# A change to a kernel

A Trainium2 kernel in Tile for eight cores. Each change is traced through the code before it is run; then its result is given, and at the end why.

## The inputs

From the reference program:

~~~python
kernel_name = 'mk_xattn_ffn_d1_seqx_r4_8fc46e'
~~~

The reference program's inputs, by name, type and shape, before any split over the cores:

~~~text
x: bfloat16 [16, 256, 256]
ctx_1024: bfloat16 [16, 256, 256]
L0_xattn_Wq: bfloat16 [256, 256]
L0_xattn_bq: bfloat16 [256]
L0_xattn_Wk: bfloat16 [256, 256]
L0_xattn_bk: bfloat16 [256]
L0_xattn_Wv: bfloat16 [256, 256]
L0_xattn_bv: bfloat16 [256]
L0_xattn_Wo: bfloat16 [256, 256]
L0_xattn_bo: bfloat16 [256]
L0_ffn_router_w: bfloat16 [8, 256]
L0_ffn_router_b: bfloat16 [8]
L0_ffn_expert_w: bfloat16 [8, 256, 256]
L0_ffn_expert_b: bfloat16 [8, 256]
~~~

## The kernel

This version passes the check below. Parts that the changes do not touch are left out, as marked.

~~~python
from contextlib import ExitStack
import numpy as np
import ml_dtypes
import concourse.bass as bass
import concourse.tile as tile
from concourse import mybir
from concourse.libnrt import PhysicalAddress
from concourse.replica_groups import get_dma_mask_from_physical, logical_to_physical_core_id
BF = mybir.dt.bfloat16
F32 = mybir.dt.float32
U32 = mybir.dt.uint32
A = mybir.AluOpType
F = mybir.ActivationFunctionType
X = mybir.AxisListType.X
ET = mybir.EngineType
def input_shard_spec():
    s = (("core_a", "core_b", "hbm"), None, None)
    return {"x": s, "ctx_1024": s, "L0_ffn_expert_w": s, "L0_ffn_expert_b": (s[0], None)}
def _tables():
    e = np.arange(128)
    swap = (e // 16) * 16 + (e % 16 + 8) % 16
    ident = np.eye(128, dtype=np.float32)
    perm = ident[:, swap]
    d = e % 16
    inv = 1.0 / 10000.0 ** (2.0 * (d % 8) / 16.0)
    ang = inv[:, None] * np.arange(256)[None, :]
    cos, sin = np.cos(ang), np.sin(ang) * np.where(d < 8, -1.0, 1.0)[:, None]
    par = (e // 16) % 2
    pm = np.stack([par == 0, par == 1], 1).astype(np.float32)
    c0 = np.concatenate([ident, perm], 1).astype(ml_dtypes.bfloat16)
    c1 = np.concatenate([cos, sin], 1).astype(ml_dtypes.bfloat16)
    iota = np.tile(np.arange(8, dtype=np.uint32).view(np.float32), (128, 1))
    hm = (np.arange(128)[:, None] // 16 == np.arange(8)[None, :]).astype(np.float32)
    c2 = np.concatenate([pm, iota, hm], 1)
    return c0, c1, c2
class Sched:
    LAT = {"T": 0.2, "V": 0.1, "S": 0.1, "P": 0.1, "X": 0.0}
    def __init__(self):
        self.ops, self.bank = {}, {}
        self.src = {}
        self.nfill = self.nmiss = 0
        self.avail = {}
    def source(self, name, t):
        self.src[name] = t
    def op(self, name, engs, dur, fn, deps, alloc=None, free=None, cls="G", late=False, bonus=0.0):
        alts = [(engs, dur)] if isinstance(engs, str) else engs
        assert name not in self.ops and name not in self.src, name
        self.ops[name] = dict(name=name, alts=alts, fn=fn, deps=deps, alloc=alloc, free=free, cls=cls, late=late, bonus=bonus, idx=len(self.ops))
    def run(self):
        ops, src = self.ops, self.src
        import json as _j
        for o in ops.values():
            print("\nOPS " + _j.dumps([o["name"], o["alts"], o["deps"], o["alloc"], o["free"], o["cls"], o["bonus"]]))
        print("\nSRC " + _j.dumps(src) + "\n")
        users = {}
        for o in ops.values():
            for d in o["deps"]:
                assert d in ops or d in src, (o["name"], d)
                users.setdefault(d, []).append(o["name"])
        cp = {}
        def path(n):
            if n not in cp:
                a = ops[n]["alts"][0]
                cp[n] = a[1] + self.LAT[a[0]] + max([path(m) for m in users.get(n, [])] + [ops[n]["bonus"]])
            return cp[n]
# ... lines 66 to 123 left out
        for t, _, n, e, _b in sorted(order, key=lambda r: (r[0], r[1])):
# ... lines 125 to 130 left out
def kernel(tc, ins, outs):
    nc = tc.nc
    V, S, P, T = nc.vector, nc.scalar, nc.gpsimd, nc.tensor
    c0, c1, c2 = (nc.inline_tensor(t, name=f"ktab{i}") for i, t in enumerate(_tables()))
    x, ctx, out = ins["x"], ins["ctx_1024"], outs[0]
    outv = out[:, :, :].rearrange("(r c) (q p) d -> c q p r d", c=2, p=128)
    with ExitStack() as es:
        cp = es.enter_context(tc.sbuf_pool(name="cst", bufs=1))
        wk = es.enter_context(tc.sbuf_pool(name="wk", bufs=3))
        sm = es.enter_context(tc.sbuf_pool(name="sm", bufs=3))
        pp = es.enter_context(tc.psum_pool(name="pp", bufs=1))
        def w2(name):
            return ins[name][:, :].rearrange("(g p) d -> p g d", p=128)
        def t2(ap):
            return ap.rearrange("(q p) d -> p q d", p=128)
        banks = {f"S{i}": pp.tile([128, 1024], F32, name=f"S{i}") for i in range(2)}
        banks.update({f"G{i}": pp.tile([128, 512], F32, name=f"G{i}") for i in range(4)})
        k0 = cp.tile([128, 2, 128], BF, name="k0")
        tab = cp.tile([128, 2, 256], BF, name="tab")
        kf = cp.tile([128, 18], F32, name="kf")
        xs = [cp.tile([128, 2, 256], BF, name=f"xs{b}") for b in range(2)]
        cs = [cp.tile([128, 2, 256], BF, name=f"cs{b}") for b in range(2)]
        wraw = {n: cp.tile([128, 2, 256], BF, name=f"w{n}") for n in "qkvo"}
        ball = cp.tile([2, 2, 16, 16], BF, name="ball")
        bal2 = cp.tile([128, 256], BF, name="bal2")
        ebc = cp.tile([128, 2], BF, name="ebc")
        rw = cp.tile([8, 256], BF, name="rw")
        ew = cp.tile([128, 2, 256], BF, name="ew")
        ewT = cp.tile([128, 2, 256], BF, name="ewT")
        EW = cp.tile([128, 8, 2, 256], BF, name="EW")
        recv = cp.tile([128, 4, 8, 256], BF, name="recv")
        mh = cp.tile([128, 2], F32, name="mh")
        wz = cp.tile([128, 512], BF, name="wz")
        vx = [cp.tile([128, 2, 16, 17], BF, name=f"vx{b}") for b in range(2)]
        ident, perm = k0[:, 0, :], k0[:, 1, :]
        BQ, BK = range(2)
        BV, BO, BR = range(3)
        def sel(r, n):
            return ident[:, r : r + 1].to_broadcast([128, n])
        pmask = kf[:, 0:2]
        iotau = kf[:, 2:10].bitcast(U32)
        hmask = kf[:, 10:18]
        es.enter_context(tc.manual_schedule())
        SP = nc.sync
        SP.dma_start(out=xs[0][:], in_=t2(x[0]))
        S.dma_start(out=k0[:], in_=c0[:, :].rearrange("p (a b) -> p a b", a=2))
        V.memset(wz[:], 0.0)
        SP.dma_start(out=cs[0][:], in_=t2(ctx[0]))
        P.dma_start(out=wraw["k"][:], in_=w2("L0_xattn_Wk"))
        V.memset(bal2[:], 0.0)
        V.memset(mh[:], -0.5)
        SP.dma_start(out=wraw["q"][:], in_=w2("L0_xattn_Wq"))
        S.dma_start(out=ball[BK : BK + 1, 0], in_=ins["L0_xattn_bk"][:].rearrange("(o h d) -> o h d", o=1, h=16))
        P.dma_start(out=ball[BQ : BQ + 1, 0], in_=ins["L0_xattn_bq"][:].rearrange("(o h d) -> o h d", o=1, h=16))
        SP.dma_start(out=tab[:], in_=c1[:, :].rearrange("p (a b) -> p a b", a=2))
        SP.dma_start(out=kf[:], in_=c2[:, :])
        SP.dma_start(out=wraw["v"][:], in_=w2("L0_xattn_Wv"))
        SP.dma_start(out=bal2[BV : BV + 1, :], in_=ins["L0_xattn_bv"][:].unsqueeze(0))
        SP.dma_start(out=cs[1][:], in_=t2(ctx[1]))
        SP.dma_start(out=xs[1][:], in_=t2(x[1]))
        SP.dma_start(out=ew[:], in_=ins["L0_ffn_expert_w"][0].rearrange("(c p) d -> p c d", p=128))
        SP.dma_start(out=ebc[:], in_=ins["L0_ffn_expert_b"][0].rearrange("(c p) -> p c", p=128))
        SP.dma_start(out=bal2[BO : BO + 1, :], in_=ins["L0_xattn_bo"][:].unsqueeze(0))
        SP.dma_start(out=bal2[BR : BR + 1, 0:8], in_=ins["L0_ffn_router_b"][:].unsqueeze(0))
        SP.dma_start(out=rw[:], in_=ins["L0_ffn_router_w"][:, :])
        SP.dma_start(out=wraw["o"][:], in_=w2("L0_xattn_Wo"))
        cc = es.enter_context(tc.collective(replica_groups=[list(range(8))], shared_outs=[recv[:], EW[:]], sems=5))
        def cpy(eng, o, i):
            if eng == "V":
                V.tensor_copy(o, i)
            elif eng == "S":
                S.activation(o, i, F.Copy)
            else:
                P.tensor_copy(o, i)
        def arms(engines):
            for arm in tc.SwitchCoreId(engines, n=128):
                node = arm.pa.node_id
                rank = arm.logical % 8
                base = arm.logical - rank
                yield arm, node, rank, base, logical_to_physical_core_id(base, node)
        def send():
            for arm, node, rank, base, dst in arms([ET.Pool]):
                if not rank:
                    cc.wait_entry_barrier(synchronizes=[recv[:]])
                    continue
                to = PhysicalAddress.from_phys(dst, node_id=node)
                mask = get_dma_mask_from_physical(arm.pa.phys, dst)
                for u in range(4):
                    cc.remote_dma(recv[:, u, rank, :], ys[u], remote_sem=cc.sems[u], pid=to.pnc, routing_id=to.rid, dma_engine_mask=mask)
        def collect():
            for arm, node, rank, base, dst in arms([ET.Pool, ET.SP]):
                if rank:
                    continue
                total = 0
                for r in range(1, 8):
                    src = logical_to_physical_core_id(base + r, node)
                    total += bin(get_dma_mask_from_physical(src, dst)).count("1")
                cc.wait_entry_barrier(synchronizes=[recv[:]])
                for u in range(4):
                    if u == 3:
                        SP.dma_start(out=out[0:2, :, :].rearrange("c (q p) d -> p (c q) d", p=128), in_=yall[:])
                    cc.wait_inc(cc.sems[u], total, acquire=[recv[:, u]])
                    SP.dma_start(out=outv[u // 2, u % 2][:, 1:8, :], in_=recv[:, u, 1:8, :])
        sch = Sched()
        sch.fill = lambda k: T.matmul(banks[k][:, 0:512], lhsT=wz[:, 0:128], rhs=wz[:], start=True, stop=True)
        op = sch.op
        B = sch.bank
        def fb(name):
            return banks[B[name]][:, 0:512]
        def hb(name):
            return banks[B[name]][:, 0:512].bitcast(BF)
        def sb(name, shape=(128, 2, 256)):
            return cp.tile(list(shape), BF, name=name)
        wT = {n: sb(f"{n}T", (128, 2, 2, 256)) for n in "qk"}
        bcol = cp.tile([128, 2, 2, 2], F32, name="bcol")
        def feat(t, g, rot):
            return t[:, rot, g * 128 : g * 128 + 128]
        ctxT = [sb(f"cT{b}") for b in range(2)]
# ... lines 249 to 251 left out
        qT = [sb(f"qr{b}") for b in range(2)]
        kz = [sb(f"kz{b}", (128, 2, 2, 256)) for b in range(2)]
        vT = sb("vT")
        stx = [cp.tile([128, 6], F32, name=f"st{u}") for u in range(4)]
        mvx = [cp.tile([128, 8], F32, name=f"mv{u}") for u in range(4)]
        yall = cp.tile([128, 4, 256], BF, name="yall")
        ys = [yall[:, u, :] for u in range(4)]
        VS512 = [("V", 0.33), ("S", 0.48)]
        VS256 = [("V", 0.20), ("S", 0.27)]
        for n, t in dict(x0=2.4, k0=2.9, c0=3.2, wk=3.6, bqk=3.7, wq=4.0, tab=4.4, kf=4.45, wv=5.05, bv=5.1, c1=5.85, x1=6.25, ew=6.65, bo=7.0, rw=7.4, wo=8.1).items():
            sch.source(n, t)
        ballf = ball[:].rearrange("p t h d -> p t (h d)")
        def bias_cols():
            def ext(e):
                for t in range(2):
                    P.tensor_copy(ball[:, 1, :, 8 * t : 8 * t + 8], ball[:, 0, :, 8 - 8 * t : 16 - 8 * t])
            def pe(e):
                for g in range(2):
                    for rot in range(2):
                        i = 4 * g + 2 * rot
                        T.matmul(fb("bcol")[:, i : i + 2], lhsT=feat(ballf, g, rot), rhs=ident[0:2, 0:2], start=True, stop=True)
            op("bext", "P", 0.46, ext, ["bqk"])
            op("bcol.t", "T", 0.10, pe, ["bext", "k0"], alloc="bcol")
            op("bcol", "V", 0.08, lambda e: V.tensor_copy(bcol[:].rearrange("p g t r -> p (g t r)"), fb("bcol")[:, 0:8]), ["bcol.t"], free="bcol")
        def tr4(name, src, dst, deps):
            def pe(e):
                tv = hb(name)[:, 0:512].rearrange("p (c k q) -> p c k q", c=2, k=2)
                for k in range(2):
                    for dc in range(2):
                        T.transpose(tv[:, dc, k, :], src[:, k, dc * 128 : dc * 128 + 128], ident)
            if len(dst.shape) == 4:
                def pr(e):
                    for rot in range(2):
                        tv = hb(name)[:, 512 * rot : 512 * rot + 512].rearrange("p (c k q) -> p c k q", c=2, k=2)
                        for k in range(2):
                            for dc in range(2):
                                T.transpose(tv[:, dc, k, :], src[:, k, dc * 128 : dc * 128 + 128], perm if rot else ident)
                def ev(e, rot):
                    cpy(e, dst[:, :, rot, :], hb(name)[:, 512 * rot : 512 * rot + 512].rearrange("p (c q) -> p c q", c=2))
                op(f"{name}.tt", "T", 0.52, pr, deps + ["k0"], alloc=name)
                for rot in range(2):
                    op(f"{name}{rot}", VS512, 0, lambda e, rot=rot: ev(e, rot), [f"{name}.tt"] + ([f"{name}0"] if rot else []), free=name if rot else None)
                return
            op(name + ".t", "T", 0.26, pe, deps + ["k0"], alloc=name)
            op(name, VS512, 0, lambda e: cpy(e, dst[:, :, 0:256], hb(name)[:, 0:512].rearrange("p (c q) -> p c q", c=2)), [name + ".t"], free=name)
        def xprep(b, eng):
            for q in range(2):
                u = 2 * b + q
                m = mvx[u]
                def stats(e, u=u, q=q):
                    V.bn_stats(stx[u][:], xs[b][:, q, :])
                def aggr(e, u=u, m=m):
                    V.bn_aggr(m[:, 0:2], stx[u][:])
                def rstd(e, m=m):
                    P.tensor_scalar(m[:, 2:3], m[:, 1:2], 1e-5, None, A.add)
                    P.tensor_tensor(m[:, 3:4], m[:, 2:3], mh[:, 0:1], A.pow)
                def norm(e, m=m, q=q):
                    o, i = xh[b][:, q, :], xs[b][:, q, :]
                    if eng == "V":
                        V.tensor_scalar(o, i, m[:, 0:1], m[:, 3:4], A.subtract, A.mult)
                    elif e == "S":
                        S.activation(o, i, F.Identity, bias=m[:, 5:6], scale=m[:, 3:4])
                    else:
                        (V if e == "V" else P).tensor_scalar(o, i, m[:, 3:4], m[:, 5:6], A.mult, A.add)
                def neg(e, m=m):
                    P.tensor_tensor(m[:, 6:7], m[:, 0:1], m[:, 3:4], A.mult)
                    P.tensor_scalar(m[:, 5:6], m[:, 6:7], -1.0, None, A.mult)
                op(f"bn{u}", "V", 0.34, stats, [f"x{b}"])
                op(f"ag{u}", "V", 0.08, aggr, [f"bn{u}"])
                op(f"rs{u}", "P", 0.8, rstd, [f"ag{u}"])
                if eng == "P":
                    op(f"ng{u}", "P", 0.42, neg, [f"rs{u}"])
                op(f"xh{u}", [("V", 0.26)] if eng == "V" else [("P", 0.53), ("V", 0.26), ("S", 0.49)], 0, norm, [f"rs{u}"] + ([f"ng{u}"] if eng == "P" else []))
                op(f"sd{u}", "P", 0.14, lambda e, m=m: P.tensor_tensor(m[:, 4:5], m[:, 2:3], m[:, 3:4], A.mult), [f"rs{u}"])
            tr4(f"xT{b}", xh[b], xhT[b], [f"xh{2 * b}", f"xh{2 * b + 1}"])
        def rope(name, cls, nblk, bsel, cosb, sinb, res, add, mm, deps, act):
            w = 256 // nblk
            tms = [cp.tile([128, nblk, w], BF, name=f"{name}{x}") for x in "cs"]
            view = lambda k: fb(name)[:, k * 256 : k * 256 + 256].rearrange("p (n w) -> p n w", n=nblk)
            op(name + ".p", "T", 0.44, lambda e: [mm(view(rot), rot) for rot in range(2)], deps, alloc=name, cls=cls)
            def part(rot, tb):
                for i in range(nblk):
                    g, r = bsel[i]
                    V.scalar_tensor_tensor(tms[rot][:, i, :], view(rot)[:, i, :], bcol[:, g, rot, r : r + 1], tb, A.add, A.mult)
            d = 0.40 if nblk == 1 else 0.53
            if act:
                raw = cp.tile([128, nblk, w], BF, name=f"{name}r")
                def evac(e):
                    for i in range(nblk):
                        g, r = bsel[i]
                        S.activation(raw[:, i, :], view(0)[:, i, :], F.Identity, bias=bcol[:, g, 0, r : r + 1])
                op(name + ".e", "S", 0.36 if nblk == 1 else 0.50, evac, [name + ".p", "bcol"])
                op(name + ".c", "V", 0.20, lambda e: V.tensor_tensor(tms[0][:], raw[:], cosb.unsqueeze(1).to_broadcast([128, nblk, w]), A.mult), [name + ".e", "tab"])
                op(name + ".s", "V", d, lambda e: part(1, sinb), [name + ".e", "tab"], free=name)
            else:
                op(name + ".c", "V", d, lambda e: part(0, cosb), [name + ".p", "bcol", "tab"])
                op(name + ".s", "V", d, lambda e: part(1, sinb), [name + ".c"], free=name)
            op(name, [("V", 0.2), ("P", 0.62)] if add == "VP" else [("V", 0.2)], 0,
               lambda e: (V if e == "V" else P).tensor_tensor(res, tms[0][:], tms[1][:], A.add), [name + ".c", name + ".s"])
        def k_all(b, g, add, mask, cls="G", act=False):
            name = f"K{b}{g}"
            def mm(ps, rot):
                for dc in range(2):
                    T.matmul(ps[:, 0, :], lhsT=feat(wT["k"][:, dc], g, rot), rhs=ctxT[b][:, dc, :], start=dc == 0, stop=dc == 1)
            rope(name, cls, 1, [(g, BK)], tab[:, 0, :], tab[:, 1, :], kr[b][:, g : g + 1, :], add, mm, ["Wk0", "Wk1", f"cT{b}"], act)
            def km(e, par):
                if e == "V":
                    V.tensor_scalar(kz[b][:, g, par, :], kr[b][:, g, :], pmask[:, par : par + 1], None, A.mult)
                elif e == "S":
                    S.activation(kz[b][:, g, par, :], kr[b][:, g, :], F.Copy, scale=pmask[:, par : par + 1])
                else:
                    P.tensor_scalar(kz[b][:, g, par, :], kr[b][:, g, :], pmask[:, par : par + 1], 1.0, A.mult, A.mult)
            for par in range(2):
                op(f"kz{b}{g}{par}", mask, 0.2, lambda e, par=par: km(e, par), [name, "kf"])
        def q_all(u, add, cls="G", act=False):
            b, q = divmod(u, 2)
            sl = slice(q * 128, q * 128 + 128)
            def mm(ps, rot):
                for g in range(2):
                    for dc in range(2):
                        T.matmul(ps[:, g, :], lhsT=feat(wT["q"][:, dc], g, rot), rhs=xhT[b][:, dc, sl], start=dc == 0, stop=dc == 1)
            rope(f"Q{u}", cls, 2, [(0, BQ), (1, BQ)], tab[:, 0, sl], tab[:, 1, sl], qT[b][:, :, sl], add, mm, ["Wq0", "Wq1", f"xT{b}"], act)
        def v_all(b):
            name = f"V{b}"
            def view():
                return fb(name).rearrange("p (k e) -> p k e", k=2)
            def pe(e):
                pv = view()
                for k in range(2):
                    for dc in range(2):
                        T.matmul(pv[:, k, :], lhsT=ctxT[b][:, dc, k * 128 : k * 128 + 128], rhs=vT[:, dc, :], start=dc == 0, stop=False)
                    T.matmul(pv[:, k, :], lhsT=sel(BV, 128), rhs=bal2[:], start=False, stop=True)
            op(name + ".p", "T", 0.75, pe, ["WvT", f"cT{b}", "bv"], alloc=name)
            op(name, [("V", 0.6), ("S", 0.48)], 0, lambda e: cpy(e, vx[b][:, :, :, 0:16], view().rearrange("p k (h d) -> p k h d", d=16)), [name + ".p"], free=name)
        rm = cp.tile([8, 2], F32, name="rm")
        rc = cp.tile([8, 256], BF, name="rc")
        rcT = cp.tile([128, 2, 8], BF, name="rcT")
        boT = cp.tile([128, 2], BF, name="boT")
        woX = cp.tile([128, 2, 264], BF, name="woX")
        cb = cp.tile([128, 16], F32, name="cb")
        t0 = cp.tile([128, 4, 8], F32, name="t0")
        def router():
            op("r0", "V", 0.34, lambda e: V.tensor_reduce(rm[:, 0:1], rw[:], X, A.add), ["rw"])
            op("r1", "V", 0.07, lambda e: V.tensor_scalar(rm[:, 1:2], rm[:, 0:1], 1.0 / 256.0, None, A.mult), ["r0"])
            op("r2", "V", 0.2, lambda e: V.tensor_scalar(rc[:], rw[:], rm[:, 1:2], None, A.subtract), ["r1"])
            def pe1(e):
                t = hb("RT")
                for dc in range(2):
                    T.transpose(t[:, 256 + dc * 8 : 264 + dc * 8], rc[:, dc * 128 : dc * 128 + 128], ident[0:8, 0:8])
                    T.transpose(t[:, dc * 128 : dc * 128 + 128], bal2[:, dc * 128 : dc * 128 + 128], ident)
            op("r3", "T", 0.4, pe1, ["r2", "bo", "bv", "k0"], alloc="RT")
            op("r4", "V", 0.08, lambda e: V.tensor_copy(rcT[:].rearrange("p c e -> p (c e)"), hb("RT")[:, 256:272]), ["r3"])
            op("r5", "V", 0.08, lambda e: V.tensor_copy(boT[:], hb("RT")[:, 0:256].rearrange("p (c e) -> p c e", c=2)[:, :, BO]), ["r3", "r4"], free="RT")
            def pe2(e):
                ps = fb("RP")
                for dc in range(2):
                    for oc in range(2):
                        T.matmul(ps[:, dc * 8 : dc * 8 + 8], lhsT=wraw["o"][:, oc, dc * 128 : dc * 128 + 128], rhs=rcT[:, oc, :], start=oc == 0, stop=oc == 1)
# ... lines 410 to 420 left out
            def tz(e):
                for u in range(4):
                    o = 32 + u * 8
                    V.scalar_tensor_tensor(t0[:, u, :], fb("RP")[:, o : o + 8], mvx[u][:, 4:5], cb[:, 0:8], A.mult, A.add)
            op("r9", "V", 0.6, tz, ["r7", "r8", "sd0", "sd1", "sd2", "sd3"], free="RP")
        recs = cp.tile([128, 64], F32, name="recs")
        def slow_unit(u):
            b, qc = divmod(u, 2)
            with tc.sbuf_pool(name=f"slow{u}", bufs=1) as sp:
                onz = sp.tile([128, 256], BF, name="onz")
                km = sp.tile([128, 2, 256], BF, name="km")
                pz = sp.tile([128, 2, 256], BF, name="pz")
                pzT = sp.tile([128, 2, 2, 128], BF, name="pzT")
                mz = sp.tile([128, 2, 4], F32, name="mz")
                with tc.For_i(0, 8, 1) as i:
                    for g in range(2):
                        sp_, tp_, op_ = banks["G0"][:, 0:256], banks["G1"][:, 0:128].bitcast(BF), banks["G2"][:, 0:16]
                        V.tensor_scalar(km[:, g, :], kr[b][:, g, :], hmask[:, bass.ds(i, 1)], None, A.mult)
                        T.matmul(sp_, lhsT=qT[b][:, g, qc * 128 : qc * 128 + 128], rhs=km[:, g, :], start=True, stop=True)
                        V.tensor_reduce(mz[:, g, 0:1], sp_, X, A.max)
                        V.tensor_scalar(mz[:, g, 1:2], mz[:, g, 0:1], -0.25, None, A.mult)
                        S.activation(pz[:, g, :], sp_, F.Exp, bias=mz[:, g, 1:2], scale=0.25, accum_out=mz[:, g, 2:3])
                        V.reciprocal(mz[:, g, 3:4], mz[:, g, 2:3])
                        for kc in range(2):
                            T.transpose(tp_[:, kc * 128 : kc * 128 + 128], pz[:, g, kc * 128 : kc * 128 + 128], ident)
                        V.tensor_copy(pzT[:, g].rearrange("p c q -> p (c q)"), tp_)
                        vxf = vx[b][:].rearrange("p k h d -> p k (h d)")
                        for kc in range(2):
                            T.matmul(op_, lhsT=pzT[:, g, kc, :], rhs=vxf[:, kc, bass.ds(i * 17 + g * 136, 16)], start=kc == 0, stop=kc == 1)
                        V.tensor_scalar(onz[:, bass.ds(i * 16 + g * 128, 16)], op_, mz[:, g, 3:4], None, A.mult)
                s2 = Sched()
                for n_, k_ in (("w", "G0"), ("c", "G1"), ("y", "G2")):
                    B[f"{n_}_z{u}"] = k_
                tail(u, False, (s2, sp, onz))
                for o in s2.ops.values():
                    o["fn"](o["alts"][0][0])
        pts = [cp.tile([128, 2, 2, 2, 128], BF, name=f"pt{i}") for i in range(4)]
        def step(n):
            u, s = divmod(n, 4)
            b, qc = divmod(u, 2)
            g, jp = divmod(s, 2)
            pt = pts[n % 4]
            def scv():
                return banks[B[f"sc{n}"]][:].rearrange("p (r a k q) -> p r a k q", r=2, a=2, k=2)
            def score(e):
                sc = scv()
                for par in range(2):
                    for kc in range(2):
                        for rt in range(2):
                            j = 2 * jp + rt
                            T.matmul(
                                sc[:, rt, par, kc, :],
                                lhsT=kz[b][32 * j : 32 * j + 32, g, par, kc * 128 : kc * 128 + 128],
                                rhs=qT[b][32 * j : 32 * j + 32, g, qc * 128 : qc * 128 + 128],
                                start=True, stop=True, tile_position=(32 * j, 0),
                            )
            def pv(e):
                o_ps = fb(f"o{u}")[:, 0:272].rearrange("p (h d) -> p h d", d=17)
                for rt in range(2):
                    for par in range(2):
                        h = 8 * g + 2 * (2 * jp + rt) + par
                        for kc in range(2):
                            T.matmul(o_ps[:, h, :], lhsT=pt[:, rt, par, kc, :], rhs=vx[b][:, kc, h, :], start=kc == 0, stop=kc == 1)
            def warm(e):
                for _ in range(2):
                    T.matmul(fb(f"o{u}")[:, 272:512], lhsT=wz[:, 0:128], rhs=wz[:, 0:240], start=True, stop=True)
            op(f"fl{n}", "T", 0.2, warm, [f"sc{n}"] + ([f"pv{n - 1}"] if n else []), alloc=f"o{u}" if s == 0 else None)
            op(f"sc{n}", "T", 0.38, score, [f"kz{b}{g}0", f"kz{b}{g}1", f"Q{u}"] + ([f"sc{n - 1}"] if n else []), alloc=f"sc{n}", cls="S")
            op(f"ex{n}", "S", 0.91, lambda e: S.activation(pt[:], scv(), F.Exp, scale=0.25), [f"sc{n}"] + ([f"pv{n - 4}"] if n >= 4 else []), free=f"sc{n}")
            op(f"pv{n}", "T", 0.30, pv, [f"ex{n}", f"V{b}", f"fl{n}"])
        def tail(u, last=False, slow=None):
            b, qc = divmod(u, 2)
            cls = "GS" if last else "G"
            pool, fx, op = (cp, "", sch.op) if slow is None else (slow[1], "z", slow[0].op)
            f = lambda name, w, dt=F32: pool.tile([128, w], dt, name=f"{name}{fx}{u if slow is None else ''}")
# ... lines 496 to 501 left out
            N = lambda s: f"{s}_{fx}{u}"
            ov = lambda: fb(f"o{u}")[:, 0:272].rearrange("p (h d) -> p h d", d=17)
            pw = lambda: fb(N("w"))
            if slow is None:
                op(N("rec"), "V", 0.17, lambda e: V.reciprocal(rec, ov()[:, :, 16]), [f"pv{4 * u + 3}"])
                op(N("on"), "V", 0.34, lambda e: V.tensor_tensor(on[:].rearrange("p (h d) -> p h d", d=16), ov()[:, :, 0:16], rec.unsqueeze(2).to_broadcast([128, 16, 16]), A.mult), [N("rec")], free=f"o{u}")
            def t_o(e):
                for dc in range(2):
                    T.transpose(hb(N("w"))[:, 528 + dc * 128 : 656 + dc * 128], on[:, dc * 128 : dc * 128 + 128], ident)
            op(N("oTt"), "T", 0.15, t_o, [N("on")] if slow is None else [], alloc=N("w"), cls=cls)
            op(N("oT"), VS256, 0, lambda e: cpy(e, oTf[:], hb(N("w"))[:, 528:784]), [N("oTt")])
            def wo(e):
                ps = pw()
                T.matmul(ps[:, 0:256], lhsT=sel(BO, 128), rhs=bal2[:], start=True, stop=False)
                T.matmul(ps[:, 0:256], lhsT=ident, rhs=xs[b][:, qc, :], start=False, stop=False)
                for dc in range(2):
                    T.matmul(ps[:, 0:256], lhsT=oT[:, dc, :], rhs=woX[:, dc, 0:256], start=False, stop=dc == 1)
                for dc in range(2):
                    T.matmul(ps[:, 256:264], lhsT=oT[:, dc, :], rhs=woX[:, dc, 256:264], start=dc == 0, stop=dc == 1)
            op(N("wo"), "T", 0.55, wo, [N("oT")] + (["WoT", "r9"] if slow is None else []))
            op(N("bn"), "V", 0.34, lambda e: V.bn_stats(s6[:], pw()[:, 0:256]), [N("wo")])
            op(N("x2"), "S", 0.27, lambda e: S.activation(x2[:], pw()[:, 0:256], F.Copy), [N("wo"), N("bn")])
            op(N("ag"), "V", 0.08, lambda e: V.bn_aggr(mv[:, 0:2], s6[:]), [N("bn")])
            op(N("lg"), "V", 0.08, lambda e: V.tensor_tensor(lg[:], pw()[:, 256:264], t0[:, u, :], A.add), [N("wo"), N("bn"), N("x2")], free=N("w"))
            def rstd(e):
                P.tensor_scalar(rs[:, 1:2], mv[:, 1:2], 1e-5, None, A.add)
                P.tensor_tensor(rs[:, 0:1], rs[:, 1:2], mh[:, 0:1], A.pow)
            def shift(e):
                P.tensor_tensor(mv[:, 2:3], mv[:, 0:1], rs[:, 0:1], A.mult)
                P.tensor_scalar(mv[:, 3:4], mv[:, 2:3], -1.0, 1.0, A.mult, A.add)
# ... lines 532 to 538 left out
            def norm(e):
                if e == "S":
                    S.activation(xb[:], x2[:], F.Identity, bias=mv[:, 3:4], scale=rs[:, 0:1])
                else:
                    (V if e == "V" else P).tensor_scalar(xb[:], x2[:], rs[:, 0:1], mv[:, 3:4], A.mult, A.add)
            op(N("xb"), [("S", 0.49), ("V", 0.33), ("P", 0.53)], 0, norm, [N("x2"), N("nm")])
            def xgf(e, g):
                o, i, m = xg[:, g, :], xb[:], mr[:, g : g + 1]
                if e == "V":
                    V.tensor_scalar(o, i, m, None, A.mult)
                elif e == "S":
                    S.activation(o, i, F.Copy, scale=m)
                else:
                    P.tensor_scalar(o, i, m, 1.0, A.mult, A.mult)
            for g in range(4):
                op(N(f"xg{g}"), [("V", 0.2), ("S", 0.40), ("P", 0.45)], 0, lambda e, g=g: xgf(e, g), [N("xb"), N("mr")])
            op(N("ex"), "S", 0.29, lambda e: S.activation(ex[:], lg[:], F.Exp, bias=sw[:, 0:1], accum_out=sw[:, 2:3]), [N("nx")])
            op(N("sr"), "V", 0.08, lambda e: V.reciprocal(sw[:, 3:4], sw[:, 2:3]), [N("ex")])
            op(N("a1"), "V", 0.07, lambda e: V.scalar_tensor_tensor(sw[:, 5:6], ix[:, 0:1], 4.0, sw[:, 3:4], A.is_ge, A.mult), [N("sr")])
            op(N("a0"), "V", 0.07, lambda e: V.tensor_tensor(sw[:, 4:5], sw[:, 3:4], sw[:, 5:6], A.subtract), [N("a1")])
            def xt(e, g):
                for dc in range(2):
                    i = (2 * g + dc) * 128
                    T.transpose(hb(N("c"))[:, i : i + 128], xg[:, g, dc * 128 : dc * 128 + 128], ident)
            for g in range(4):
                op(N(f"xt{g}"), "T", 0.13, lambda e, g=g: xt(e, g), [N(f"xg{g}")] + ([N("xt0")] if g else []), alloc=N("c") if g == 0 else None, cls=cls)
            xf = xTf[:]
            if last:
# ... lines 567 to 573 left out
            def ymm(e, g, j):
                for dc in range(2):
                    T.matmul(fb(N("y"))[:, j], lhsT=xT[:, g, dc, :], rhs=ew4[:, g, dc], start=g == 0 and dc == 0, stop=g == 3 and dc == 1)
            def ymj(e, g, j):
                for dc in range(2):
                    T.matmul(fb(N(f"y{j}_"))[:, 0:256], lhsT=xT[:, g, dc, :], rhs=ew4[:, g, dc, j, :], start=g == 0 and dc == 0, stop=g == 3 and dc == 1)
# ... lines 580 to 594 left out
        one = cp.tile([128, 128], BF, name="one")
        def ones(e):
            P.memset(one[:], 1.0)
            for b in range(2):
                P.memset(vx[b][:, :, :, 16:17], 1.0)
# ... lines 600 to 604 left out
        KM = [("V", 0.2), ("P", 0.45), ("S", 0.40)]
# ... lines 606 to 616 left out
        ews = cp.tile([128, 2], F32, name="ews")
        ewc = cp.tile([128, 2], F32, name="ewc")
        ew2 = sb("ew2")
        op("es", "V", 0.6, lambda e: V.tensor_reduce(ews[:], ew[:], X, A.add), ["ew"], bonus=8.0)
        op("ed", "V", 0.07, lambda e: V.tensor_tensor(ewc[:], ebc[:], ews[:], A.subtract), ["es"])
        op("ec", "V", 0.07, lambda e: V.tensor_scalar(ewc[:], ewc[:], 1.0 / 256.0, None, A.mult), ["ed"])
        def ewadd(e, c):
            if e == "V":
                V.tensor_scalar(ew2[:, c, :], ew[:, c, :], ewc[:, c : c + 1], None, A.add)
            else:
                P.tensor_scalar(ew2[:, c, :], ew[:, c, :], ewc[:, c : c + 1], 1.0, A.add, A.mult)
        for c in range(2):
            op(f"ew2{c}", [("V", 0.2), ("P", 0.5)], 0, lambda e, c=c: ewadd(e, c), ["ec"])
        tr4("ewT", ew2, ewT, ["ew20", "ew21"])
        def bcast(e):
            cc.remote_dma_broadcast_einops(
                EW[:].rearrange("p r c o -> p r (c o)"), ewT[:].rearrange("p c o -> p (c o)"), remote_sem=cc.sems[4], repeat="R p f -> S p R f"
            )
        op("bc", "P", 0.3, bcast, ["ewT"])
        op("bcw", "X", 4.5, lambda e: None, ["bc"])
        op("EW", "T", 0.1, lambda e: cc.wait_inc(cc.sems[4], 16, acquire=[EW[:]]), ["bcw"])
        tr4("cT1", cs[1], ctxT[1], ["c1"])
        xprep(1, "P")
        for g in range(2):
# ... lines 641 to 650 left out
        for _ in range(6):
            T.matmul(banks["G3"][:], lhsT=wz[:, 0:128], rhs=wz[:], start=True, stop=True)
        ck = cp.tile([128, 64], F32, name="ck")
        ckl = cp.tile([128, 64], F32, name="ckl")
        okb = cp.tile([128, 64], BF, name="okb")
        cnt = cp.tile([1, 65], F32, name="cnt")
        HI = 1.0e20
        GOOD = int(np.float32(128 * 64).view(np.int32))
        def within(e):
            P.tensor_scalar(ck[:], recs[:], HI, None, A.is_le)
            P.tensor_scalar(ckl[:], recs[:], 1.0 / HI, None, A.is_ge)
            P.tensor_tensor(okb[:], ck[:], ckl[:], A.mult)
# ... lines 663 to 675 left out
~~~

## The check

Each version is built for the chip and then run in the instruction-level simulator with its race detector on. The run must end, and the outputs must be finite and agree with the reference within bounds. A version can fail by a data race, a semaphore race, a deadlock, NaN or inf, wrong values, a read of memory that it has not written, or a refusal by the build. The simulator fills memory that was never written with NaN and refuses most reads of bytes that still belong to an earlier tile. Tile gives a tile its slot at its first write; tiles of one tag take their slots in the order in which the code first writes them, while other ready work may be reordered; a deadlock over slots is found when the kernel is built.

## Change 1, to the kernel above

~~~diff
--- before.py
+++ after.py
@@ -18,16 +18,14 @@
     return {"x": s, "ctx_1024": s, "L0_ffn_expert_w": s, "L0_ffn_expert_b": (s[0], None)}
 def _tables():
     e = np.arange(128)
-    swap = (e // 16) * 16 + (e % 16 + 8) % 16
     ident = np.eye(128, dtype=np.float32)
-    perm = ident[:, swap]
     d = e % 16
     inv = 1.0 / 10000.0 ** (2.0 * (d % 8) / 16.0)
     ang = inv[:, None] * np.arange(256)[None, :]
     cos, sin = np.cos(ang), np.sin(ang) * np.where(d < 8, -1.0, 1.0)[:, None]
     par = (e // 16) % 2
     pm = np.stack([par == 0, par == 1], 1).astype(np.float32)
-    c0 = np.concatenate([ident, perm], 1).astype(ml_dtypes.bfloat16)
+    c0 = ident.astype(ml_dtypes.bfloat16)
     c1 = np.concatenate([cos, sin], 1).astype(ml_dtypes.bfloat16)
     iota = np.tile(np.arange(8, dtype=np.uint32).view(np.float32), (128, 1))
     hm = (np.arange(128)[:, None] // 16 == np.arange(8)[None, :]).astype(np.float32)
@@ -48,10 +46,6 @@
         self.ops[name] = dict(name=name, alts=alts, fn=fn, deps=deps, alloc=alloc, free=free, cls=cls, late=late, bonus=bonus, idx=len(self.ops))
     def run(self):
         ops, src = self.ops, self.src
-        import json as _j
-        for o in ops.values():
-            print("\nOPS " + _j.dumps([o["name"], o["alts"], o["deps"], o["alloc"], o["free"], o["cls"], o["bonus"]]))
-        print("\nSRC " + _j.dumps(src) + "\n")
         users = {}
         for o in ops.values():
             for d in o["deps"]:
@@ -145,7 +139,7 @@
             return ap.rearrange("(q p) d -> p q d", p=128)
         banks = {f"S{i}": pp.tile([128, 1024], F32, name=f"S{i}") for i in range(2)}
         banks.update({f"G{i}": pp.tile([128, 512], F32, name=f"G{i}") for i in range(4)})
-        k0 = cp.tile([128, 2, 128], BF, name="k0")
+        ident = cp.tile([128, 128], BF, name="ident")
         tab = cp.tile([128, 2, 256], BF, name="tab")
         kf = cp.tile([128, 18], F32, name="kf")
         xs = [cp.tile([128, 2, 256], BF, name=f"xs{b}") for b in range(2)]
@@ -162,7 +156,6 @@
         mh = cp.tile([128, 2], F32, name="mh")
         wz = cp.tile([128, 512], BF, name="wz")
         vx = [cp.tile([128, 2, 16, 17], BF, name=f"vx{b}") for b in range(2)]
-        ident, perm = k0[:, 0, :], k0[:, 1, :]
         BQ, BK = range(2)
         BV, BO, BR = range(3)
         def sel(r, n):
@@ -173,7 +166,7 @@
         es.enter_context(tc.manual_schedule())
         SP = nc.sync
         SP.dma_start(out=xs[0][:], in_=t2(x[0]))
-        S.dma_start(out=k0[:], in_=c0[:, :].rearrange("p (a b) -> p a b", a=2))
+        S.dma_start(out=ident[:], in_=c0[:, :])
         V.memset(wz[:], 0.0)
         SP.dma_start(out=cs[0][:], in_=t2(ctx[0]))
         P.dma_start(out=wraw["k"][:], in_=w2("L0_xattn_Wk"))
@@ -182,19 +175,19 @@
         SP.dma_start(out=wraw["q"][:], in_=w2("L0_xattn_Wq"))
         S.dma_start(out=ball[BK : BK + 1, 0], in_=ins["L0_xattn_bk"][:].rearrange("(o h d) -> o h d", o=1, h=16))
         P.dma_start(out=ball[BQ : BQ + 1, 0], in_=ins["L0_xattn_bq"][:].rearrange("(o h d) -> o h d", o=1, h=16))
+        SP.dma_start(out=xs[1][:], in_=t2(x[1]))
         SP.dma_start(out=tab[:], in_=c1[:, :].rearrange("p (a b) -> p a b", a=2))
         SP.dma_start(out=kf[:], in_=c2[:, :])
         SP.dma_start(out=wraw["v"][:], in_=w2("L0_xattn_Wv"))
         SP.dma_start(out=bal2[BV : BV + 1, :], in_=ins["L0_xattn_bv"][:].unsqueeze(0))
         SP.dma_start(out=cs[1][:], in_=t2(ctx[1]))
-        SP.dma_start(out=xs[1][:], in_=t2(x[1]))
         SP.dma_start(out=ew[:], in_=ins["L0_ffn_expert_w"][0].rearrange("(c p) d -> p c d", p=128))
         SP.dma_start(out=ebc[:], in_=ins["L0_ffn_expert_b"][0].rearrange("(c p) -> p c", p=128))
         SP.dma_start(out=bal2[BO : BO + 1, :], in_=ins["L0_xattn_bo"][:].unsqueeze(0))
         SP.dma_start(out=bal2[BR : BR + 1, 0:8], in_=ins["L0_ffn_router_b"][:].unsqueeze(0))
         SP.dma_start(out=rw[:], in_=ins["L0_ffn_router_w"][:, :])
         SP.dma_start(out=wraw["o"][:], in_=w2("L0_xattn_Wo"))
-        cc = es.enter_context(tc.collective(replica_groups=[list(range(8))], shared_outs=[recv[:], EW[:]], sems=5))
+        cc = es.enter_context(tc.collective(replica_groups=[list(range(8))], shared_outs=[recv[:], EW[:]], sems=6))
         def cpy(eng, o, i):
             if eng == "V":
                 V.tensor_copy(o, i)
@@ -208,15 +201,19 @@
                 rank = arm.logical % 8
                 base = arm.logical - rank
                 yield arm, node, rank, base, logical_to_physical_core_id(base, node)
+        PIECES = [(0, 0, 128), (1, 0, 128), (2, 0, 128), (3, 0, 64), (3, 64, 128)]
         def send():
-            for arm, node, rank, base, dst in arms([ET.Pool]):
+            own = out[0:2, :, :].rearrange("c (q p) d -> p (c q) d", p=128)
+            for arm, node, rank, base, dst in arms([ET.Pool, ET.Activation, ET.SP]):
                 if not rank:
                     cc.wait_entry_barrier(synchronizes=[recv[:]])
+                    S.dma_start(out=own[:, 0:3, :], in_=yall[:, 0:3, :])
+                    S.dma_start(out=own[:, 3:4, :], in_=yall[:, 3:4, :])
                     continue
                 to = PhysicalAddress.from_phys(dst, node_id=node)
                 mask = get_dma_mask_from_physical(arm.pa.phys, dst)
-                for u in range(4):
-                    cc.remote_dma(recv[:, u, rank, :], ys[u], remote_sem=cc.sems[u], pid=to.pnc, routing_id=to.rid, dma_engine_mask=mask)
+                for i, (u, lo, hi) in enumerate(PIECES):
+                    cc.remote_dma(recv[lo:hi, u, rank, :], ys[u][lo:hi, :], remote_sem=cc.sems[i], pid=to.pnc, routing_id=to.rid, dma_engine_mask=mask)
         def collect():
             for arm, node, rank, base, dst in arms([ET.Pool, ET.SP]):
                 if rank:
@@ -226,11 +223,9 @@
                     src = logical_to_physical_core_id(base + r, node)
                     total += bin(get_dma_mask_from_physical(src, dst)).count("1")
                 cc.wait_entry_barrier(synchronizes=[recv[:]])
-                for u in range(4):
-                    if u == 3:
-                        SP.dma_start(out=out[0:2, :, :].rearrange("c (q p) d -> p (c q) d", p=128), in_=yall[:])
-                    cc.wait_inc(cc.sems[u], total, acquire=[recv[:, u]])
-                    SP.dma_start(out=outv[u // 2, u % 2][:, 1:8, :], in_=recv[:, u, 1:8, :])
+                for i, (u, lo, hi) in enumerate(PIECES):
+                    cc.wait_inc(cc.sems[i], total, acquire=[recv[lo:hi, u]])
+                    SP.dma_start(out=outv[u // 2, u % 2][lo:hi, 1:8, :], in_=recv[lo:hi, u, 1:8, :])
         sch = Sched()
         sch.fill = lambda k: T.matmul(banks[k][:, 0:512], lhsT=wz[:, 0:128], rhs=wz[:], start=True, stop=True)
         op = sch.op
@@ -258,7 +253,7 @@
         ys = [yall[:, u, :] for u in range(4)]
         VS512 = [("V", 0.33), ("S", 0.48)]
         VS256 = [("V", 0.20), ("S", 0.27)]
-        for n, t in dict(x0=2.4, k0=2.9, c0=3.2, wk=3.6, bqk=3.7, wq=4.0, tab=4.4, kf=4.45, wv=5.05, bv=5.1, c1=5.85, x1=6.25, ew=6.65, bo=7.0, rw=7.4, wo=8.1).items():
+        for n, t in dict(x0=2.4, k0=2.9, c0=3.2, wk=3.6, bqk=3.7, wq=4.0, x1=4.4, tab=4.8, kf=4.85, wv=5.45, bv=5.5, c1=6.25, ew=6.65, bo=7.0, rw=7.4, wo=8.1).items():
             sch.source(n, t)
         ballf = ball[:].rearrange("p t h d -> p t (h d)")
         def bias_cols():
@@ -278,19 +273,19 @@
                 tv = hb(name)[:, 0:512].rearrange("p (c k q) -> p c k q", c=2, k=2)
                 for k in range(2):
                     for dc in range(2):
-                        T.transpose(tv[:, dc, k, :], src[:, k, dc * 128 : dc * 128 + 128], ident)
+                        T.transpose(tv[:, dc, k, :], src[:, k, dc * 128 : dc * 128 + 128], ident[:])
             if len(dst.shape) == 4:
-                def pr(e):
-                    for rot in range(2):
-                        tv = hb(name)[:, 512 * rot : 512 * rot + 512].rearrange("p (c k q) -> p c k q", c=2, k=2)
-                        for k in range(2):
-                            for dc in range(2):
-                                T.transpose(tv[:, dc, k, :], src[:, k, dc * 128 : dc * 128 + 128], perm if rot else ident)
                 def ev(e, rot):
-                    cpy(e, dst[:, :, rot, :], hb(name)[:, 512 * rot : 512 * rot + 512].rearrange("p (c q) -> p c q", c=2))
-                op(f"{name}.tt", "T", 0.52, pr, deps + ["k0"], alloc=name)
-                for rot in range(2):
-                    op(f"{name}{rot}", VS512, 0, lambda e, rot=rot: ev(e, rot), [f"{name}.tt"] + ([f"{name}0"] if rot else []), free=name if rot else None)
+                    src_ = hb(name)[:, 0:512].rearrange("p (c h t d) -> p c h t d", c=2, t=2, d=8)
+                    dst_ = dst[:, :, rot, :].rearrange("p c (h t d) -> p c h t d", t=2, d=8)
+                    if not rot:
+                        cpy(e, dst[:, :, 0, :], hb(name)[:, 0:512].rearrange("p (c q) -> p c q", c=2))
+                        return
+                    for t in range(2):
+                        cpy(e, dst_[:, :, :, t, :], src_[:, :, :, 1 - t, :])
+                op(name + ".t", "T", 0.26, pe, deps + ["k0"], alloc=name)
+                op(f"{name}0", VS512, 0, lambda e: ev(e, 0), [f"{name}.t"])
+                op(f"{name}1", [("V", 0.40), ("S", 0.54)], 0, lambda e: ev(e, 1), [f"{name}.t", f"{name}0"], free=name)
                 return
             op(name + ".t", "T", 0.26, pe, deps + ["k0"], alloc=name)
             op(name, VS512, 0, lambda e: cpy(e, dst[:, :, 0:256], hb(name)[:, 0:512].rearrange("p (c q) -> p c q", c=2)), [name + ".t"], free=name)
@@ -341,7 +336,7 @@
                         g, r = bsel[i]
                         S.activation(raw[:, i, :], view(0)[:, i, :], F.Identity, bias=bcol[:, g, 0, r : r + 1])
                 op(name + ".e", "S", 0.36 if nblk == 1 else 0.50, evac, [name + ".p", "bcol"])
-                op(name + ".c", "V", 0.20, lambda e: V.tensor_tensor(tms[0][:], raw[:], cosb.unsqueeze(1).to_broadcast([128, nblk, w]), A.mult), [name + ".e", "tab"])
+                op(name + ".c", [("V", 0.20), ("P", 0.62)], 0, lambda e: (V if e == "V" else P).tensor_tensor(tms[0][:], raw[:], cosb.unsqueeze(1).to_broadcast([128, nblk, w]), A.mult), [name + ".e", "tab"])
                 op(name + ".s", "V", d, lambda e: part(1, sinb), [name + ".e", "tab"], free=name)
             else:
                 op(name + ".c", "V", d, lambda e: part(0, cosb), [name + ".p", "bcol", "tab"])
@@ -398,7 +393,7 @@
                 t = hb("RT")
                 for dc in range(2):
                     T.transpose(t[:, 256 + dc * 8 : 264 + dc * 8], rc[:, dc * 128 : dc * 128 + 128], ident[0:8, 0:8])
-                    T.transpose(t[:, dc * 128 : dc * 128 + 128], bal2[:, dc * 128 : dc * 128 + 128], ident)
+                    T.transpose(t[:, dc * 128 : dc * 128 + 128], bal2[:, dc * 128 : dc * 128 + 128], ident[:])
             op("r3", "T", 0.4, pe1, ["r2", "bo", "bv", "k0"], alloc="RT")
             op("r4", "V", 0.08, lambda e: V.tensor_copy(rcT[:].rearrange("p c e -> p (c e)"), hb("RT")[:, 256:272]), ["r3"])
             op("r5", "V", 0.08, lambda e: V.tensor_copy(boT[:], hb("RT")[:, 0:256].rearrange("p (c e) -> p c e", c=2)[:, :, BO]), ["r3", "r4"], free="RT")
@@ -442,7 +437,7 @@
                         S.activation(pz[:, g, :], sp_, F.Exp, bias=mz[:, g, 1:2], scale=0.25, accum_out=mz[:, g, 2:3])
                         V.reciprocal(mz[:, g, 3:4], mz[:, g, 2:3])
                         for kc in range(2):
-                            T.transpose(tp_[:, kc * 128 : kc * 128 + 128], pz[:, g, kc * 128 : kc * 128 + 128], ident)
+                            T.transpose(tp_[:, kc * 128 : kc * 128 + 128], pz[:, g, kc * 128 : kc * 128 + 128], ident[:])
                         V.tensor_copy(pzT[:, g].rearrange("p c q -> p (c q)"), tp_)
                         vxf = vx[b][:].rearrange("p k h d -> p k (h d)")
                         for kc in range(2):
@@ -458,36 +453,29 @@
         def step(n):
             u, s = divmod(n, 4)
             b, qc = divmod(u, 2)
-            g, jp = divmod(s, 2)
+            g, kc = divmod(s, 2)
             pt = pts[n % 4]
             def scv():
-                return banks[B[f"sc{n}"]][:].rearrange("p (r a k q) -> p r a k q", r=2, a=2, k=2)
+                return banks[B[f"sc{n}"]][:].rearrange("p (r j a q) -> p r j a q", r=2, j=2, a=2)
             def score(e):
                 sc = scv()
                 for par in range(2):
-                    for kc in range(2):
-                        for rt in range(2):
-                            j = 2 * jp + rt
-                            T.matmul(
-                                sc[:, rt, par, kc, :],
-                                lhsT=kz[b][32 * j : 32 * j + 32, g, par, kc * 128 : kc * 128 + 128],
-                                rhs=qT[b][32 * j : 32 * j + 32, g, qc * 128 : qc * 128 + 128],
-                                start=True, stop=True, tile_position=(32 * j, 0),
-                            )
+                    for j in range(4):
+                        T.matmul(
+                            sc[:, j % 2, j // 2, par, :],
+                            lhsT=kz[b][32 * j : 32 * j + 32, g, par, kc * 128 : kc * 128 + 128],
+                            rhs=qT[b][32 * j : 32 * j + 32, g, qc * 128 : qc * 128 + 128],
+                            start=True, stop=True, tile_position=(32 * j, 0),
+                        )
             def pv(e):
                 o_ps = fb(f"o{u}")[:, 0:272].rearrange("p (h d) -> p h d", d=17)
-                for rt in range(2):
+                for j in range(4):
                     for par in range(2):
-                        h = 8 * g + 2 * (2 * jp + rt) + par
-                        for kc in range(2):
-                            T.matmul(o_ps[:, h, :], lhsT=pt[:, rt, par, kc, :], rhs=vx[b][:, kc, h, :], start=kc == 0, stop=kc == 1)
-            def warm(e):
-                for _ in range(2):
-                    T.matmul(fb(f"o{u}")[:, 272:512], lhsT=wz[:, 0:128], rhs=wz[:, 0:240], start=True, stop=True)
-            op(f"fl{n}", "T", 0.2, warm, [f"sc{n}"] + ([f"pv{n - 1}"] if n else []), alloc=f"o{u}" if s == 0 else None)
+                        h = 8 * g + 2 * j + par
+                        T.matmul(o_ps[:, h, :], lhsT=pt[:, j % 2, j // 2, par, :], rhs=vx[b][:, kc, h, :], start=kc == 0, stop=kc == 1)
             op(f"sc{n}", "T", 0.38, score, [f"kz{b}{g}0", f"kz{b}{g}1", f"Q{u}"] + ([f"sc{n - 1}"] if n else []), alloc=f"sc{n}", cls="S")
             op(f"ex{n}", "S", 0.91, lambda e: S.activation(pt[:], scv(), F.Exp, scale=0.25), [f"sc{n}"] + ([f"pv{n - 4}"] if n >= 4 else []), free=f"sc{n}")
-            op(f"pv{n}", "T", 0.30, pv, [f"ex{n}", f"V{b}", f"fl{n}"])
+            op(f"pv{n}", "T", 0.30, pv, [f"ex{n}", f"V{b}"] + ([f"pv{n - 1}"] if n else []), alloc=f"o{u}" if s == 0 else None)
         def tail(u, last=False, slow=None):
             b, qc = divmod(u, 2)
             cls = "GS" if last else "G"
@@ -507,13 +495,13 @@
                 op(N("on"), "V", 0.34, lambda e: V.tensor_tensor(on[:].rearrange("p (h d) -> p h d", d=16), ov()[:, :, 0:16], rec.unsqueeze(2).to_broadcast([128, 16, 16]), A.mult), [N("rec")], free=f"o{u}")
             def t_o(e):
                 for dc in range(2):
-                    T.transpose(hb(N("w"))[:, 528 + dc * 128 : 656 + dc * 128], on[:, dc * 128 : dc * 128 + 128], ident)
+                    T.transpose(hb(N("w"))[:, 528 + dc * 128 : 656 + dc * 128], on[:, dc * 128 : dc * 128 + 128], ident[:])
             op(N("oTt"), "T", 0.15, t_o, [N("on")] if slow is None else [], alloc=N("w"), cls=cls)
             op(N("oT"), VS256, 0, lambda e: cpy(e, oTf[:], hb(N("w"))[:, 528:784]), [N("oTt")])
             def wo(e):
                 ps = pw()
                 T.matmul(ps[:, 0:256], lhsT=sel(BO, 128), rhs=bal2[:], start=True, stop=False)
-                T.matmul(ps[:, 0:256], lhsT=ident, rhs=xs[b][:, qc, :], start=False, stop=False)
+                T.matmul(ps[:, 0:256], lhsT=ident[:], rhs=xs[b][:, qc, :], start=False, stop=False)
                 for dc in range(2):
                     T.matmul(ps[:, 0:256], lhsT=oT[:, dc, :], rhs=woX[:, dc, 0:256], start=False, stop=dc == 1)
                 for dc in range(2):
@@ -559,7 +547,7 @@
             def xt(e, g):
                 for dc in range(2):
                     i = (2 * g + dc) * 128
-                    T.transpose(hb(N("c"))[:, i : i + 128], xg[:, g, dc * 128 : dc * 128 + 128], ident)
+                    T.transpose(hb(N("c"))[:, i : i + 128], xg[:, g, dc * 128 : dc * 128 + 128], ident[:])
             for g in range(4):
                 op(N(f"xt{g}"), "T", 0.13, lambda e, g=g: xt(e, g), [N(f"xg{g}")] + ([N("xt0")] if g else []), alloc=N("c") if g == 0 else None, cls=cls)
             xf = xTf[:]
@@ -617,7 +605,14 @@
         ews = cp.tile([128, 2], F32, name="ews")
         ewc = cp.tile([128, 2], F32, name="ewc")
         ew2 = sb("ew2")
-        op("es", "V", 0.6, lambda e: V.tensor_reduce(ews[:], ew[:], X, A.add), ["ew"], bonus=8.0)
+        ejunk = sb("ejunk")
+        def esum(e):
+            if e == "V":
+                V.tensor_reduce(ews[:], ew[:], X, A.add)
+            else:
+                for c in range(2):
+                    S.activation(ejunk[:, c, :], ew[:, c, :], F.Copy, accum_out=ews[:, c : c + 1])
+        op("es", [("V", 0.6), ("S", 0.9)], 0, esum, ["ew"])
         op("ed", "V", 0.07, lambda e: V.tensor_tensor(ewc[:], ebc[:], ews[:], A.subtract), ["es"])
         op("ec", "V", 0.07, lambda e: V.tensor_scalar(ewc[:], ewc[:], 1.0 / 256.0, None, A.mult), ["ed"])
         def ewadd(e, c):
@@ -630,11 +625,11 @@
         tr4("ewT", ew2, ewT, ["ew20", "ew21"])
         def bcast(e):
             cc.remote_dma_broadcast_einops(
-                EW[:].rearrange("p r c o -> p r (c o)"), ewT[:].rearrange("p c o -> p (c o)"), remote_sem=cc.sems[4], repeat="R p f -> S p R f"
+                EW[:].rearrange("p r c o -> p r (c o)"), ewT[:].rearrange("p c o -> p (c o)"), remote_sem=cc.sems[5], repeat="R p f -> S p R f"
             )
         op("bc", "P", 0.3, bcast, ["ewT"])
         op("bcw", "X", 4.5, lambda e: None, ["bc"])
-        op("EW", "T", 0.1, lambda e: cc.wait_inc(cc.sems[4], 16, acquire=[EW[:]]), ["bcw"])
+        op("EW", "T", 0.1, lambda e: cc.wait_inc(cc.sems[5], 16, acquire=[EW[:]]), ["bcw"])
         tr4("cT1", cs[1], ctxT[1], ["c1"])
         xprep(1, "P")
         for g in range(2):
~~~

### Trace

1. Hunks in order.
- `_tables`: `swap` and `perm` go; `c0` becomes [128,128] bf16.
- `run`: the prints go.
- `k0` is replaced by the tile `ident` [128,128], with its load and its uses as `ident[:]`.
- The `xs[1]` load moves earlier on SP.
- Collective: `sems` goes 5 to 6; `PIECES` has five entries; `send` and `collect` change; rank 0 stores its own rows from S.
- `sch.source` times change.
- `tr4`: four transposes in place of eight; the rotated copy is built by two strided copies.
- `rope`: `.c` may run on P.
- `step`: the step index now splits `kc` instead of head pairs; the layouts of `sc` and `pt` and the allocation of `o{u}` change; `warm`/`fl` go.
- `es`: may run on S, through `ejunk`.
- The broadcast uses `sems[5]`.

2. Does `ident` hold the right bytes? `S.dma_start(out=ident[:], in_=c0[:, :])` fills all 128 by 128 elements. `sel` slices `ident[:, r : r + 1]`, and `ident[0:2, 0:2]` stays a legal slice. The dependency name `k0` survives in `sch.source`. No printed line still uses `perm` or `k0` as a tile.

3. Does the rotated weight keep the old permutation? Old column q came from `swap[q]`, which exchanges the two halves of each 16-block. PSUM columns are c*256 + k*128 + q, so each c has 256 features in 16 blocks (h=16, t=2, d=8). `cpy(e, dst_[:, :, :, t, :], src_[:, :, :, 1 - t, :])` writes t=0 from half 1 and t=1 from half 0, which is the same exchange. V and S may read bf16 from PSUM at 2-byte alignment, and these runs start on 16 bytes. The bank is freed by `{name}1`, which depends on `{name}0`. The rotation is equivalent.

4. Semaphores: pieces use `sems[0]` to `sems[4]`, the broadcast `sems[5]`, and six are allocated. Can two increments meet one wait? For i=0, seven senders each send one piece on `sems[0]`; i=3 is u=3, partitions 0:64; i=4 is u=3, 64:128, on its own semaphore. `total` sums the seven masks as before. The mask is passed explicitly for the 64-partition pieces too; how its count maps to increments for half pieces is up to `remote_dma`, and the Trainium skill does not say otherwise. No two printed pieces share a semaphore.

5. Rank 0's own store: `own[:, 0:3, :]` then `own[:, 3:4, :]` cover r=0 of each batch and token half, read from `yall`, which Tile tracks. `collect` writes only rows `1:8` of each unit, so the DRAM regions are disjoint. S is a DMA-capable issuer, and Activation is now in the arm's engine list. Nothing overlaps here.

6. `es` on S: `F.Copy` of each [128,256] slice with `accum_out=ews[:, c : c + 1]` gives the row sum in fp32. Both columns are written before `ed`. `ejunk` is write-only. `rope` on P reads `raw`, `tab` and writes `tms`, all SBUF, so the PSUM restriction on that engine is not touched. The earlier `xs[1]` load has no overwritten neighbour.

7. Scores. A tile S has 1024 fp32 per partition, two banks. With `"p (r j a q) -> p r j a q"`, r selects the bank and each (j//2, par) takes 128 columns. For par=0: j=0 goes to bank 0, columns 0:128, row tile 0; j=1 to bank 1, row tile 32; j=2 to bank 0, columns 256:384, row tile 64; j=3 to bank 1, row tile 96. Is that safe? Previously j = 2*jp + rt and bank = rt, so in one step each bank had a single row tile. Now row tiles 0 and 64 both write bank 0, all quadrants, with only j=1 between. The Trainium skill, on PSUM, says different row tiles may not access one PSUM bank at the same time, and that software must order them. Queue order is the only thing present; no wait stands between j=0 and j=2. This is a real hazard of a bank conflict. Whether the simulator's detector models overlap between row tiles is not shown by the printed lines, so it stays possible rather than certain.

8. Does `pt` agree with the scores? `ex` copies the whole layout, and pv reads `pt[:, j % 2, j // 2, par, :]`, the same index as the score write. h = 8g + 2j + par agrees with partition block 32j and parity. `ex{n}` still waits for `pv{n-4}`, so the four `pt` buffers are protected.

9. pv accumulation. Now one step is one `kc`: s=0 is g=0,kc=0; s=1 is g=0,kc=1; s=2 is g=1,kc=0; s=3 is g=1,kc=1. The output `o_ps[:, h, :]` is 17 columns in one bank `o{u}`, all 128 partitions. The matmul is `start=kc == 0, stop=kc == 1`. What do the starts do to each other? The PSUM page of the Trainium skill states that a first-flag matmul clears the written bits of the whole 2 KiB bank over the quadrants it writes, not only its own columns.
- s=0, h=0: start clears the bank's bits, writes columns 0:17, sets their bits.
- h=1: start clears all bits again, including those of 0:17, and sets 17:34.
- h=4: clears 0:68, sets 68:85.
- h=7: clears everything, sets 119:136 only.

10. s=1, kc=1, `start=False`. h=0: the bits of 0:17 are clear, so the product overwrites the kc=0 partial. The same holds for h=1 to h=6. Only h=7 finds its bits set and adds. For s=2, s=3 the same occurs with h=8 to 14 overwritten and h=15 added. Fourteen of sixteen heads keep only keys 128 to 255.

11. Could something save it? The old loop ran `kc` innermost, so each head finished both halves before the next start; that property is gone. Removing `warm` removes another bank-wide clear, but the eight starts of the step themselves remain. The added dependency `pv{n-1}` orders steps and does not restore bits. No memset of `o{u}` is present, and the flags do start.

12. Does the loss stay finite and visible? Column 16 of each head, the sum of exponentials, loses the same half, so `rec` is a reciprocal of a positive number and `on` is a softmax over the second 128 keys. That is finite, no NaN, and the `recs` range test (1e-20 to 1e20) would not notice it, so the slow path should not be taken. The attention output of fourteen heads is a different average, which then feeds the residual, the router's top choice and the expert. The left-out parts of pe2, router, run and tail cannot restore lost partial sums.

13. Ranking. On a chip the overwritten partial sums occur on every schedule, since T executes pv in order. The bank shared by row tiles would be met earlier in time, but its detection is possible only. Nothing else examined fails. The forecast is finite output with wrong values, with a bank conflict as the main alternative.

Verdict before the run: it gives wrong values (chance of passing: 6 in 100).

### Result

The version failed with a data race.

~~~text
concourse.bass_interp.WorkerRaceCondition: Worker process crashed during simulation: 1 (exit code 1), 2 (exit code 1), 3 (exit code 1), 4 (exit code 1), 5 (exit code 1), 6 (exit code 1), 7 (exit code 1), 8 (exit code 1)
Worker 1 raised bass_rust.PsumBankConflict: PSUM bank conflict (core 0): PE WRITE(S0_106) and the earlier PE WRITE(S0_106) both use PSUM bank 0, partitions 0-31, and nothing orders them: the earlier instruction is PE instruction #152 and engine PE is only synchronized with PE instructions through #118. PSUM collision: two Tensor Engine matmuls from different row tiles (stationary operands at SBUF partitions 0 and 64, tiling mode 32x128) write the same PSUM bank quadrant (partitions 0-127 and 0-127) without ordering. The PE array runs different row tiles of one tiling mode concurrently; on trn2 [cut]
Prior Instruction I-426 :  PE Matmult out=[dt.float32@S0_106_set:[[1024, 128], [1, 128]]] in=[dt.bfloat16@qr0_173_set:[[512, 32], [1, 128]], dt.bfloat16@kz0_175_set:[[1024, 32], [1, 128]]] start_tensor_calc=True stop_tensor_calc=True tile_size=(32, 128) tile_position=(0, 0) ldweights=False  layer=timed_kernel
Current Instruction I-428 :  PE Matmult out=[dt.float32@S0_106_set+256:[[1024, 128], [1, 128]]] in=[dt.bfloat16@qr0_173_set+32768:[[512, 32], [1, 128]], dt.bfloat16@kz0_175_set+65536:[[1024, 32], [1, 128]]] start_tensor_calc=True stop_tensor_calc=True tile_size=(32, 128) tile_position=(64, 0) ldweights=False  layer=timed_kernel
Prior Instruction Traceback:
File "kernel.py", line 661, in kernel
sch.run()
File "kernel.py", line 122, in run
ops[n]["fn"](e)
File "kernel.py", line 464, in score
T.matmul(
~~~

## Trying a fix

Step 7 holds: I-426 (j=0, position 0) and I-428 (j=2, position 64, offset 256) share `S0` bank 0; the message is cut. Four row tiles need four banks, so the step must return to two. Restoring `kc` innermost also mends steps 9 and 10.

~~~diff
--- before.py
+++ after.py
@@ -454,24 +454,27 @@
             u, s = divmod(n, 4)
             b, qc = divmod(u, 2)
-            g, kc = divmod(s, 2)
+            g, jp = divmod(s, 2)
             pt = pts[n % 4]
             def scv():
-                return banks[B[f"sc{n}"]][:].rearrange("p (r j a q) -> p r j a q", r=2, j=2, a=2)
+                return banks[B[f"sc{n}"]][:].rearrange("p (r a k q) -> p r a k q", r=2, a=2, k=2)
             def score(e):
                 sc = scv()
                 for par in range(2):
-                    for j in range(4):
-                        T.matmul(
-                            sc[:, j % 2, j // 2, par, :],
-                            lhsT=kz[b][32 * j : 32 * j + 32, g, par, kc * 128 : kc * 128 + 128],
-                            rhs=qT[b][32 * j : 32 * j + 32, g, qc * 128 : qc * 128 + 128],
-                            start=True, stop=True, tile_position=(32 * j, 0),
-                        )
+                    for kc in range(2):
+                        for rt in range(2):
+                            j = 2 * jp + rt
+                            T.matmul(
+                                sc[:, rt, par, kc, :],
+                                lhsT=kz[b][32 * j : 32 * j + 32, g, par, kc * 128 : kc * 128 + 128],
+                                rhs=qT[b][32 * j : 32 * j + 32, g, qc * 128 : qc * 128 + 128],
+                                start=True, stop=True, tile_position=(32 * j, 0),
+                            )
             def pv(e):
                 o_ps = fb(f"o{u}")[:, 0:272].rearrange("p (h d) -> p h d", d=17)
-                for j in range(4):
+                for rt in range(2):
                     for par in range(2):
-                        h = 8 * g + 2 * j + par
-                        T.matmul(o_ps[:, h, :], lhsT=pt[:, j % 2, j // 2, par, :], rhs=vx[b][:, kc, h, :], start=kc == 0, stop=kc == 1)
+                        h = 8 * g + 2 * (2 * jp + rt) + par
+                        for kc in range(2):
+                            T.matmul(o_ps[:, h, :], lhsT=pt[:, rt, par, kc, :], rhs=vx[b][:, kc, h, :], start=kc == 0, stop=kc == 1)
             op(f"sc{n}", "T", 0.38, score, [f"kz{b}{g}0", f"kz{b}{g}1", f"Q{u}"] + ([f"sc{n - 1}"] if n else []), alloc=f"sc{n}", cls="S")
             op(f"ex{n}", "S", 0.91, lambda e: S.activation(pt[:], scv(), F.Exp, scale=0.25), [f"sc{n}"] + ([f"pv{n - 4}"] if n >= 4 else []), free=f"sc{n}")
~~~

Within a step each bank of an `S` tile now takes one row tile, and its next score step comes after the `ex` that reads it. Each head closes its sum before the next start clears bits. The op table, the removed `warm` and the allocation by `pv` stay as in the failing version, so the schedule should too. The split sends with `sems[3]` and `sems[4]`, and the store from S, are untested and could hide a further fault. Chance of passing: 80 in 100.

The patched version passed the check.

The pass confirms that one row tile per bank in a step removes the conflict, and that the values hold; the patched version was not run on a chip. The patch cures the fault but gives up the split by `kc`. "Four row tiles need four banks" and "must return" are too strong: waits between all neighbouring uses of one bank by different row tiles (j=0 and j=2 in bank 0, j=1 and j=3 in bank 1, and again from one `par` to the next) would also serve, if `pv` were mended too. That `ex` protects the next score step rests partly on left-out lines.

## Why change 1 failed

The PSUM page of the Trainium skill decides it: different row tiles may not write one bank and quadrant at the same time, and software must order them. Before the change `rt` chose both the row tile and the bank, which kept the two apart within a step.

A chip is harmed too: the page reports row-tile collisions measured on trn2, with error 1004 at four or more fp32 columns per matmul; these have 128.

The trace in hindsight. Step 7 found the pair, then closed with "possible rather than certain", on the ground that the detector's treatment of row tiles was not printed. The rule it had just cited needs no such evidence. Step 13 repeated the slip and ranked wrong values above the bank conflict, although it admitted that the conflict is met earlier; the verdict therefore named the wrong failure.

Steps 9 to 11 hold by the zero-region rule. This second fault was never run to its outcome; the patched version removes it together with the first. Step 12's claim that the slow path is not taken rests partly on lines left out and stays likely only.

Step 7's "no wait stands between j=0 and j=2" was the deciding fact.

To carry over. When a change re-indexes row-tiled matmuls, list the row tile, tiling mode and PSUM bank of each write in issue order; two row tiles of one tiling mode in one bank and quadrant with only TensorE queue order between them is a fault by itself.
